# A change to a kernel

A Trainium2 kernel in raw Bass. Each change is traced through the code before it is run; then its result is given, and at the end why.

## The kernel

This version passes the check below. Parts that the changes do not touch are left out, as marked.

~~~python
from contextlib import ExitStack
import numpy as np
import concourse.bass as bass
from concourse import mybir
F32 = mybir.dt.float32
F32R = mybir.dt.float32r
I32 = mybir.dt.int32
ALU = mybir.AluOpType
ACT = mybir.ActivationFunctionType
AX = mybir.AxisListType
P = 128
BIG = -1.0e30
# ... lines 13 to 15 left out
def wait_past(eng, sem, count):
    if isinstance(count, int) and count <= 0:
        return
    eng.wait_ge(sem, count)
class Chain:
    def __init__(self, sem, per_batch):
        self.sem, self.per_batch, self.n = sem, per_batch, 0
# ... lines 23 to 30 left out
def build(nc, x, condB_zX, condB_zY, condB_zR, itok_B_0_2, itok_B_0_7, itok_B_0_6,
          L1_W1, L1_b1, L1_v, L2_w, L2_b, L3_dw, L3_db, L3_uw, L3_ub, L3_g, L3_b, out):
    B, S, D = x.shape
    A = L1_W1.shape[1]
    NJ = S // P
    KD = D // P
    NC = NJ // 2
    NSUB, NPROF = L2_w.shape[0], L3_dw.shape[0]
    assert A == P and NJ == 8 and KD == 4
    HALF = S // 2
    NB = NJ * NJ
    MASK = P + NB + NJ
    YB, XB, OB = 3, 2, 4
    EDGE = 32
    with ExitStack() as ctx:
        def sb(name, shape, dt=F32):
            return ctx.enter_context(nc.sbuf_tensor(name, shape, dt))
        def ps(name, cols):
            return ctx.enter_context(nc.psum_tensor(name, [P, cols], F32))
        def sem(name):
            return ctx.enter_context(nc.semaphore(name))
        ident = sb("ident", [P, P])
        masks = sb("masks", [P, 3, MASK])
        ones = sb("ones", [P, P])
        v_col = sb("v_col", [P, 1])
        b1_col = sb("b1_col", [P, 1])
        w1 = sb("w1", [P, KD, A])
        raw3 = sb("raw3", [P, 3, B])
        iota_i = sb("iota_i", [P, NJ], I32)
        table = sb("table", [P, TABLE, B])
        xn = sb("xn", [P, NC, 2, D + 2])
        xu = sb("xu", [P, NC, 2, D])
        xd = sb("xd", [P, 2, 2, D])
        mask = sb("mask", [P, MASK])
        pn = sb("pn", [P, S])
        th_pt = sb("th_pt", [P, NJ, P + 1])
        th, pt = th_pt[:, :, :].rearrange("p j l -> p (j l)")[:, 0:S], th_pt
        alb = sb("alb", [P, S])
        filler = pn[:, 0:512]
        small = sb("small", [P, 344])
        prod = sb("prod", [P, 2, NJ, NJ])
        x2f = sb("x2f", [P, 2, S])
        x1, x1t, x2h, x2l = [], [], [], []
        for q in range(2):
            with nc.sbuf_tensor(f"x1t{q}", [P, KD, S], F32) as a:
                x1t.append(a)
            x2l.append(sb(f"x2l{q}", [P, KD, S], F32R))
            with nc.sbuf_tensor(f"x1{q}", [P, KD, NJ, P], F32) as a:
                x1.append(a)
            x2h.append(sb(f"x2h{q}", [P, KD, S], F32R))
        wn_wd = sb("wn_wd", [P, KD + 1, D])
        wn = wn_wd[:, 0:KD, :]
        wd = wn_wd[:, KD, :].rearrange("p (k a) -> p k a", a=P)
        w_diagonal = wn_wd[:, :, :].rearrange("p k h -> p (k h)").rearrange("p (k h) -> p k h", h=D + P)[:, :, 0:P]
        wth = sb("wth", [P, KD, D], F32R)
        wtl = sb("wtl", [P, KD, D], F32R)
        vh = sb("vh", [P, KD, P], F32R)
        vl = sb("vl", [P, KD, P], F32R)
        wu = sb("wu", [P, D])
        wuh = sb("wuh", [P, 2, D], F32R)
        wul = sb("wul", [P, 2, D], F32R)
# ... lines 92 to 97 stand in the diff
        up_row = sb("up_row", [P, D])
        zf = x2f[:, 0, :]
        zh = sb("zh", [P, S], F32R)
        zl = sb("zl", [P, S], F32R)
        x3 = sb("x3", [P, XB, D])
        o_sb = sb("o_sb", [P, OB, D])
        strip = o_sb[:, 0, 0:P + 2]
        beside = o_sb[:, 0, 2 * P:3 * P]
        sides = o_sb[:, 0, 3 * P:4 * P]
        ends_f = o_sb[0:2 * EDGE, 1:3, :].rearrange("p i (j m) -> p (i j) m", m=P)
        edges = o_sb[0:EDGE, 3, :]
        ends = zh[0:2 * EDGE, :].rearrange("p (j m) -> p j m", m=P)
        edge_parts = zl[0:2 * EDGE, 0:D]
        edges_y = x3[0:EDGE, 0, :]
        square0 = x2f[:, :, :].rearrange("p i (j d) -> p i j d", j=2)
        stats = sb("stats", [P, OB, 6])
        mv = sb("mv", [P, OB, 2])
        norm = sb("norm", [P, 2 * OB + 2])
        ve, rstd = norm[:, 0:OB], norm[:, OB:2 * OB]
        minus_half, carrier = norm[:, 2 * OB:2 * OB + 1], norm[:, 2 * OB + 1:2 * OB + 2]
        ys = [ps(f"y{i}", D) for i in range(YB)]
        NF = 5
        front_ps = ctx.enter_context(nc.psum_tensor("front_ps", [P, NF, 512], F32))
        pair_a = front_ps[:, 0:2, :].rearrange("p b n -> p (b n)")
        pair_b = front_ps[:, 2:4, :].rearrange("p b n -> p (b n)")
        cbank = front_ps[:, 4, :]
        hidden_ps = (cbank, pair_a[:, 0:512])
        scalars = pair_a[:, 0:3 * B]
        row_ps = [ys[0][:, :], ys[1][:, :], ys[2][:, :], cbank] * 2
        W_PARTS = ((0, 1), (2,), (3,))
        w_ps = (pair_b, cbank, pair_a[:, 0:D])
        w0_ps = (ys[0], ys[1], ys[2], ys[0])
        def w_parts(n):
            return 3 * n + (1 if n else 0)
        SN, ZG = cbank[:, 0:NJ], cbank[:, NJ:2 * NJ]
        BZ = pair_a[:, 512:513]
        GROUPS = ((0, 3), (3, 6), (6, 8))
        GROUP_BANK = ((0, 1, 2), (3, 4, 2))
        GROUP_ORDER = (2, 0, 1)
        NG = len(GROUPS)
        off = [0]
        def cols(n):
            off[0] += n
            return small[:, off[0] - n:off[0]]
        MI = cols(NJ)
        MDIAG, MCAR, M, NEGM = cols(NJ), cols(NJ), cols(NJ), cols(NJ)
        KM = cols(NB)
        ARG = cols(2 * NJ + NB)
        EX = cols(2 * NJ + NB)
        E_ROW, KAP, ALH = EX[:, 0:NJ], EX[:, NJ:NJ + NB], EX[:, NJ + NB:]
        ZD, CC, ZT, RZ, AL = cols(NJ), cols((KD + 1) * NJ), cols(NJ), cols(NJ), cols(NJ)
        ZT2 = cols(NJ)
        const_in = sem("const_in")
        scalars_in = sem("scalars_in")
        ends_made = sem("ends_made")
        edges_in = sem("edges_in")
        strip_made = sem("strip_made")
        beside_made = sem("beside_made")
        rows_summed = sem("rows_summed")
        rows_taken = sem("rows_taken")
        const_made = sem("const_made")
        table_made = sem("table_made")
        edges_clear = sem("edges_clear")
        edges_scaled = sem("edges_scaled")
        edges_split = sem("edges_split")
        sides_made = sem("sides_made")
        ends_ready = sem("ends_ready")
        rows_seeded = sem("rows_seeded")
        sides_added = sem("sides_added")
        squared = sem("squared")
        rows_filled = sem("rows_filled")
        ones_made = sem("ones_made")
        scalars_ps = sem("scalars_ps")
        products_made = sem("products_made")
        carry_made = sem("carry_made")
        wt_loaded = sem("wt_loaded")
        wn_loaded = sem("wn_loaded")
        row_loaded = sem("row_loaded")
        start_ready = sem("start_ready")
        rest_ready = sem("rest_ready")
        mask_loaded = sem("mask_loaded")
        up_loaded = sem("up_loaded")
        halo = sem("halo")
        c_done = sem("c_done")
        pool_a = sem("pool_a")
        scaled_rows = sem("scaled_rows")
        around = sem("around")
        own_done = sem("own_done")
        l0_done = sem("l0_done")
        xt_ps = sem("xt_ps")
        x1t_ready = sem("x1t_ready")
        h_ps = sem("h_ps")
        th_ready = sem("th_ready")
        sc_ps = sem("sc_ps")
        sn_ps = sem("sn_ps")
        sb_read = sem("sb_read")
        arg_ready = sem("arg_ready")
        ex_ready = sem("ex_ready")
        negm_ready = sem("negm_ready")
        p_exp = sem("p_exp")
        g_ps = sem("g_ps")
        cc_ready = sem("cc_ready")
        al_ready = sem("al_ready")
        pn_ready = sem("pn_ready")
        al_ps = sem("al_ps")
        pt_ps = sem("pt_ps")
        alb_ready = sem("alb_ready")
        pt_ready = sem("pt_ready")
        p_mm = sem("p_mm")
        x2s = sem("x2s")
        x2h_ready = sem("x2h_ready")
        x2l_ready = sem("x2l_ready")
        wn_ready = sem("wn_ready")
        v_ps = sem("v_ps")
# ... lines 212 to 217 stand in the diff
        banks_cleared = sem("banks_cleared")
        wtl_ready = sem("wtl_ready")
        wuh_ready = sem("wuh_ready")
        wul_ready = sem("wul_ready")
        g_loaded = [sem(f"g_loaded{q}") for q in range(2)]
        z_ps = sem("z_ps")
        zf_ready = sem("zf_ready")
        zl_ready = sem("zl_ready")
        y_ps = sem("y_ps")
        y_seeded = sem("y_seeded")
        x3_ready = sem("x3_ready")
        u_ps = sem("u_ps")
        y_free = sem("y_free")
        last_sum = sem("last_sum")
        last_stored = [sem(f"last_stored{i}") for i in range(OB)]
        mv_ready = sem("mv_ready")
        ve_ready = sem("ve_ready")
        rstd_ready = sem("rstd_ready")
        scaled = sem("scaled")
        dve_front = sem("dve_front")
        dve_back = sem("dve_back")
        dve_setup = sem("dve_setup")
        pool_own = sem("pool_own")
        x_loaded = [sem(f"x_loaded{c}") for c in range(NC)]
        above_loaded = [sem(f"above_loaded{c}") for c in range(NC)]
        below_added = [sem(f"below_added{c}") for c in range(NC)]
        base_stored = [sem(f"base_stored{i}") for i in range(XB)]
        stored = [sem(f"stored{i}") for i in range(OB)]
        LAST, FIRST_LAST = B - 1, 2
        CONST_DMAS, SCALAR_DMAS, EDGE_DMAS, CONST_MADE = 3, 3, 4, 3
        ABOVE_DMAS = [4] + [1] * (NC - 1)
        BELOW_DMAS = [1] * (NC - 1) + [4]
        def bank(b, t):
            return ys[(NJ * b + t) % YB]
        def half(h):
            return slice(h * HALF, (h + 1) * HALF)
        def blk(j):
            return slice(j * P, (j + 1) * P)
        def run(opening, first, steady, last):
            opening()
            first()
            for b in range(B - 2):
                steady(b, b + 1, b + 2, 1 - b % 2)
            steady(B - 2, B - 1, None, 1)
            last()
        def scalar(which, n):
            return table[:, which, n:n + 1]
        block = ctx.enter_context(nc.Block())
        @block.sync
        def _(sp):
            def col(a):
                return a.rearrange("(p o) -> p o", o=1)
            def load_first(c):
                r0 = c * 2 * P
                sp.dma_start(xn[:, c, :, 1:D + 1], x[0:1, r0:r0 + 2 * P, :].rearrange(
                    "b (j p) d -> p (b j) d", p=P)).then_inc(x_loaded[c], 16)
            def load_constants():
                sp.dma_start(w1[:, :, :], L1_W1.rearrange("(k p) a -> p k a", p=P)).then_inc(const_in, 16)
                sp.dma_start(b1_col[:, :], col(L1_b1)).then_inc(const_in, 16)
                sp.dma_start(v_col[:, :], col(L1_v)).then_inc(const_in, 16)
            def load_above(n, c):
# ... lines 279 to 323 left out
            def load_linear(n):
                subject, profile, _ = tokens[n]
                wait_past(sp, wt_ps, w_parts(n))
                wait_past(sp, bz_ps, n)
                sp.dma_start(wn, L2_w[bass.ds(subject, 1), :, :].rearrange(
                    "s (k p) h -> p (s k) h", p=P)).then_inc(wn_loaded, 16)
                sp.dma_start(wd, L3_dw[bass.ds(profile, 1), :, :].rearrange(
                    "s (k p) h -> p (s k) h", p=P)).then_inc(wt_loaded, 16)
                sp.dma_start(b_col[:, :], L2_b[bass.ds(subject, 1), :].rearrange(
                    "s (k p) -> p (s k)", p=P), allow_slow_non_contiguous=True).then_inc(wt_loaded, 16)
                wait_past(sp, bz_ready, n)
                sp.dma_start(bd_col[:, :], L3_db[bass.ds(profile, 1), :].rearrange("s p -> p s")
                             ).then_inc(wt_loaded, 16)
# ... lines 337 to 396 left out
        def _(pool):
# ... lines 398 to 420 left out
            def constants():
# ... lines 422 to 433 left out
                link(pool.tensor_scalar(count[1], count[0], -1.0, float(S + 1), ALU.mult, ALU.add))
                pool.memset(count[2], float(S - 1)).then_inc(const_made, 1)
                pool.memset(minus_half[:, :], -0.5).then_inc(const_made, 1)
            def add_below(m, c):
                r0, size = c * 2 * P, 2 * P
                pool.wait_ge(above_loaded[c], 16 * ABOVE_DMAS[c] * m)
                def add(dst, lo, hi):
# ... lines 441 to 445 left out
                    pool.dma_start(dst, src, accum_op=ALU.add).then_inc(below_added[c], 16)
                if c == NC - 1:
                    add(xu[:, c, 0, :], r0 + 1, r0 + 1 + P)
                    add(xu[0:112, c, 1, :], r0 + P + 1, r0 + P + 113)
                    add(xu[112:P - 1, c, 1, :], r0 + P + 113, S)
                    add(xu[P - 1:P, c, 1, :], S - 2, S - 1)
                else:
                    add(xu[:, c, :, :], r0 + 1, r0 + 1 + size)
            def left_and_right(m, c):
                pool.wait_ge(halo, NC * m + c + 1)
                wait_past(pool, l0_done, NC * m + c - 1)
                pool.tensor_tensor(xd[:, c % 2, :, :], xn[:, c, :, 0:D], xn[:, c, :, 2:D + 2],
                                   ALU.add).then_inc(pool_a, 1)
            def start_sum(n):
                pool.wait_ge(row_loaded, 48 * n + 48)
                row = start_row[:, n % 2, :]
                pool.tensor_tensor(row, row, up_row[:, :], ALU.add).then_inc(start_ready, 1)
# ... lines 463 to 471 left out
            def finish(b, t):
                pool.wait_ge(scaled, NJ * b + t + 1)
                pool.wait_ge(base_stored[t % XB], 16 * (NJ // XB * b + t // XB) + 32)
                pool.dma_start(out[bass.ds(b, 1), blk(t), :].rearrange("b p d -> p (b d)"),
                               o_sb[:, t % OB, :], accum_op=ALU.add).then_inc(stored[t % OB], 16)
# ... lines 477 to 560 left out
        def _(pe):
            mm = pe.matmul
            def split_product(dst, parts, first, last):
                for q, (lhs, rhs) in enumerate(parts):
                    ins = mm(dst, lhs, rhs, start=first and q == 0, stop=last and q == len(parts) - 1,
# ... lines 566 to 570 left out
                pe.wait_ge(l0_done, NC * n + c + 1)
                wait_past(pe, *((wtl_ready, w_parts(n) - 2), (wtl_ready, w_parts(n)), (x1t_ready, NC * n + 1),
                                (x1t_ready, NC * n + 2))[c])
                if n == 1 and c == 1:
                    pe.wait_ge(zf_ready, 4)
                pair = (pair_b, pair_a)[c % 2]
                for k in range(KD):
                    for j in range(2):
                        ins = pe.transpose(pair[:, k * 2 * P + j * P:k * 2 * P + (j + 1) * P],
                                           x1[q][:, k, 2 * c + j, :], ident[:, :])
                ins.then_inc(xt_ps, 1)
            def fill(bank):
                pe.wait_ge(edges_clear, 1)
                mm(bank, filler[:, 0:P], filler, start=True, stop=True).then_inc(rows_filled, 1)
            def keep_warm():
                pe.wait_ge(edges_clear, 1)
                mm(pair_b[:, 0:512], filler[:, 0:P], filler, start=True, stop=True)
            def spread_scalars():
                pe.wait_ge(scalars_in, 16 * SCALAR_DMAS)
                pe.wait_ge(ones_made, 1)
                mm(scalars, ones[0:1, :], raw3[0:1, :, :].rearrange("p q b -> p (q b)"), start=True, stop=True
                   ).then_inc(scalars_ps, 1)
            def sum_sides(t):
                pe.wait_ge(rows_seeded, t + 1)
                if t == 0:
                    pe.wait_ge(sides_made, 1)
                mm(row_ps[t], sides, xn[:, t // 2, t % 2, 1:D + 1], start=False, stop=False, skip_group_check=True)
            def sum_ends(t):
                if t == 0:
                    pe.wait_ge(ends_ready, 1)
                    pe.wait_ge(edges_split, 2)
                mm(row_ps[t], ends[:, t, :], edge_parts, start=False, stop=True, skip_group_check=True
                   ).then_inc(rows_summed, 1)
            def score_hidden(n, q, h):
                pe.wait_ge(x1t_ready, NC * n + 2 * h + 2)
                if n == 0:
                    pe.wait_ge(const_in, 16 * CONST_DMAS)
                    pe.wait_ge(rows_taken, NJ)
                if h == 0:
                    wait_past(pe, x2s, KD * NG * n)
                    wait_past(pe, wtl_ready, w_parts(n) - 1)
                for k in range(KD):
                    ins = mm(hidden_ps[h], w1[:, k, :], x1t[q][:, k, half(h)],
                             start=k == 0, stop=k == KD - 1)
                ins.then_inc(h_ps, 1)
            def spread_scores(n, h):
                pe.wait_ge(th_ready, 2 * n + h + 1)
                pe.wait_ge(x1t_ready, NC * n + 3)
                mm(pair_b[:, half(h)], v_col[:, 0:1].to_broadcast([P, P]), th[:, half(h)], start=True, stop=True
                   ).then_inc(sc_ps, 1)
            def scores_by_row(n):
                pe.wait_ge(th_ready, 2 * n + 2)
                for j in range(NJ):
                    ins = mm(SN[:, j:j + 1], th[:, blk(j)], v_col[:, :], start=True, stop=True)
                ins.then_inc(sn_ps, 1)
            def down_through_w(n):
                pe.wait_ge(wn_ready, n + 1)
                pe.wait_ge(wt_loaded, 48 * n + 48)
                pe.wait_ge(th_ready, 2 * n + 2)
                for hb in range(KD):
                    for ob in range(KD):
# ... lines 632 to 640 stand in the diff
                pe.wait_ge(ex_ready, n + 1)
                mm(ZG, ones[:, :], E_ROW, start=True, stop=True).then_inc(g_ps, 1)
            def transpose_w(n, part):
                if part == 0:
                    pe.wait_ge(x2s, KD * NG * (n + 1))
                for hb in W_PARTS[part]:
                    if hb == 3:
                        pe.wait_ge(zf_ready, 4 * n + 4)
                    for ob in range(KD):
                        ins = pe.transpose(w_ps[part][:, (hb - W_PARTS[part][0]) * D + ob * P:
                                                      (hb - W_PARTS[part][0]) * D + (ob + 1) * P],
                                           wn[:, ob, blk(hb)], ident[:, :])
                ins.then_inc(wt_ps, 1)
            def transpose_first_w(hb):
                pe.wait_ge(wn_ready, 1)
                pe.wait_ge(rows_taken, NJ)
                if hb == 3:
                    pe.wait_ge(wtl_ready, 1)
                for ob in range(KD):
                    ins = pe.transpose(w0_ps[hb][:, blk(ob)], wn[:, ob, blk(hb)], ident[:, :])
                ins.then_inc(wt_ps, 1)
            def clear_banks():
                pe.wait_ge(wtl_ready, 4)
                for t in range(YB):
                    ins = mm(ys[t][:, :], ends[0:1, 3, :], zh[0:1, 0:D], start=True, stop=True)
                ins.then_inc(banks_cleared, 1)
            def transpose_p(n, h):
                pe.wait_ge(pn_ready, 2 * n + h + 1)
                pe.wait_ge(vl_ready, n + 1)
                pe.wait_ge(bz_ready, n + 1)
                for j in range(4 * h, 4 * h + 4):
                    ins = pe.transpose(pair_a[:, blk(j)], pn[:, blk(j)], ident[:, :])
                ins.then_inc(pt_ps, 1)
            def transpose_alpha(n):
                pe.wait_ge(al_ready, n + 1)
                pe.wait_ge(sb_read, 2 * n + 2)
                for j in range(NJ):
                    ins = pe.transpose(pair_b[:, blk(j)], AL[:, j:j + 1].to_broadcast([P, P]), ident[:, :])
                ins.then_inc(al_ps, 1)
            def pool_blocks(n, q, k, groups):
                for g in groups:
                    j0, j1 = GROUPS[g]
                    last = [NG * u + GROUP_ORDER.index(v) for u in range(k) for v in range(NG)
                            if GROUP_BANK[u % 2][v] == GROUP_BANK[k % 2][g]]
                    if last:
                        pe.wait_ge(x2s, KD * NG * n + max(last) + 1)
                    elif k == 0 and g < 2:
                        pe.wait_ge(pt_ready, 2 * n + g + 1)
                    else:
                        pe.wait_ge(alb_ready, n + 1)
                        pe.wait_ge(pt_ready, 2 * n + 2)
                    for j in range(j0, j1):
                        o = (j - j0) * (P + 1)
                        ins = mm(front_ps[:, GROUP_BANK[k % 2][g], o:o + P + 1], x1[q][:, k, j, :],
                                 pt[:, j, :], start=True, stop=True)
                if g == NG - 1:
                    ins.then_inc(p_mm, 1)
            def adapter_down(n, q):
                pe.wait_ge(x2s, KD * NG * n + 3 * NG)
                pe.wait_ge(vl_ready, n + 1)
                for h, ks in ((0, (0, 1, 2)), (1, (0, 1, 2)), (0, (3,)), (1, (3,))):
# ... lines 702 to 1143 left out
        def _(dve):
# ... lines 1145 to 1148 left out
            def clear_tiles():
                dve.memset(filler, 0.0).then_inc(edges_clear, 1)
                dve.memset(edges, 0.0).then_inc(edges_clear, 1)
                dve.memset(ones[:, :], 1.0).then_inc(ones_made, 1)
                dve.memset(ends_f, 0.0).then_inc(edges_clear, 1)
                dve.wait_ge(strip_made, 1)
                dve.tensor_tensor(beside, strip[:, 0:P], strip[:, 2:P + 2],
                                  ALU.add).then_inc(beside_made, 1)
            def write_table():
# ... lines 1158 to 1160 left out
                    ins.then_inc(dve_setup, 1)
                    dve.wait_ge(dve_setup, made[0])
                dve.wait_ge(scalars_ps, 1)
                zx, zy, zr = (scalars[:, q * B:(q + 1) * B] for q in range(3))
                link(dve.tensor_copy(table[:, Z_X:Z_Y + 1, :], scalars[:, 0:2 * B].rearrange("p (q b) -> p q b", b=B)))
                link(dve.tensor_scalar(table[:, MINUS_R, :], zr, -1.0, None, ALU.mult))
                centre = table[:, CENTRE, :]
                link(dve.tensor_scalar(centre, zx, -2.0, 1.0, ALU.mult, ALU.add))
                link(dve.scalar_tensor_tensor(out=centre, in0=zy, scalar=-2.0, in1=centre,
                                              op0=ALU.mult, op1=ALU.add))
                dve.tensor_tensor(centre, centre, zr, ALU.add).then_inc(table_made, 1)
                dve.wait_ge(table_made, 1)
            def make_sides():
                dve.wait_ge(beside_made, 1)
                dve.tensor_scalar(beside, beside, scalar(Z_Y, 0), None, ALU.mult).then_inc(beside_made, 1)
                dve.wait_ge(beside_made, 2)
                dve.scalar_tensor_tensor(out=sides, in0=strip[:, 1:P + 1], scalar=scalar(CENTRE, 0),
                                         in1=beside, op0=ALU.mult, op1=ALU.add).then_inc(sides_made, 1)
            def make_ends():
                dve.wait_ge(ends_made, 1)
                dve.tensor_copy(ends, ends_f).then_inc(ends_ready, 1)
            def split_edges():
                dve.wait_ge(edges_scaled, 1)
                dve.wait_ge(edges_split, 1)
                dve.tensor_tensor(edge_parts[EDGE:2 * EDGE, :], edges_y, edge_parts[0:EDGE, :].bitcast(F32),
                                  ALU.subtract).then_inc(edges_split, 1)
            def add_sides(c):
                dve.wait_ge(halo, c + 1)
                wait_past(dve, rows_seeded, 2 * c - 2)
                dve.tensor_tensor(xd[:, c % 2, :, :], xn[:, c, :, 0:D], xn[:, c, :, 2:D + 2],
                                  ALU.add).then_inc(sides_added, 1)
            def add_around(m, c):
                dve.wait_ge(scaled_rows, NC * (m - 1) + c + 1)
                dve.wait_ge(pool_a, NC * (m - 1) + c + 1)
                dve.scalar_tensor_tensor(out=xu[:, c, :, :], in0=xd[:, c % 2, :, :], scalar=scalar(Z_X, m),
                                         in1=xu[:, c, :, :], op0=ALU.mult, op1=ALU.add
                                         ).then_inc(around, 1)
            def first_diffuse(q, c):
                dve.wait_ge(squared, c + 1)
                for j in range(2):
                    dve.wait_ge(rows_summed, 2 * c + j + 1)
                    ins = dve.scalar_tensor_tensor(
                        out=x1[q][:, :, 2 * c + j, :], in0=square0[:, c % 2, j, :].rearrange("p (k i) -> p k i", i=P),
                        scalar=scalar(MINUS_R, 0), in1=row_ps[2 * c + j].rearrange("p (k i) -> p k i", i=P),
                        op0=ALU.mult, op1=ALU.add)
                    ins.then_inc(rows_taken, 1)
                dve.wait_ge(rows_taken, 2 * c + 2)
                dve.sem_inc(l0_done, 1)
            def times_x(m, c):
                dve.wait_ge(c_done, NC * (m - 1) + c + 1)
                dve.tensor_tensor(xd[:, c % 2, :, :], xd[:, c % 2, :, :], xn[:, c, :, 1:D + 1],
                                  ALU.mult).then_inc(own_done, 1)
            def diffuse(m, q, c):
                dve.wait_ge(own_done, NC * (m - 1) + c + 1)
                wait_past(dve, y_ps, NJ * (m - 2) + 2 * c + 2)
                dve.tensor_tensor(x1[q][:, :, 2 * c:2 * c + 2, :].rearrange("p k j i -> p j k i"),
                                  xd[:, c % 2, :, :].rearrange("p j (k i) -> p j k i", i=P),
                                  xu[:, c, :, :].rearrange("p j (k i) -> p j k i", i=P),
                                  ALU.add).then_inc(l0_done, 1)
            def add_identity(n):
                if n == 0:
                    dve.wait_ge(const_made, 1)
# ... lines 1223 to 1228 stand in the diff
                wait_past(dve, pt_ps, 2 * n)
                spread = pair_b[:, half(h)].rearrange("p (j l) -> p j l", l=P)
                own_mask = mask[:, 0:P].rearrange("p (o l) -> p o l", o=1).to_broadcast([P, NJ // 2, P])
                dve.wait_ge(sc_ps, 2 * n + h + 1)
                if h == 0:
                    front.start()
                front.mark(dve.tensor_tensor(pn[:, half(h)].rearrange("p (j l) -> p j l", l=P),
                                             spread, own_mask, ALU.add))
                dve.tensor_reduce(MI[:, 4 * h:4 * h + 4], spread, AX.X, ALU.max).then_inc(sb_read, 1)
            def maxima(n):
                front.wait(dve, n)
                front.mark(dve.tensor_reduce(MDIAG, pn[:, :].rearrange("p (j l) -> p j l", l=P),
                                             AX.X, ALU.max))
                dve.wait_ge(sb_read, 2 * n + 2)
                mi_all = MI.rearrange("p (o i) -> p o i", o=1).to_broadcast([P, NJ, NJ])
                front.mark(dve.tensor_tensor(by_j(KM), by_j(mask[:, P:P + NB]), mi_all, ALU.add))
                front.wait(dve, n)
                front.mark(dve.tensor_reduce(MCAR, by_j(KM), AX.X, ALU.max))
                dve.wait_ge(sn_ps, n + 1)
                front.mark(dve.tensor_tensor(ARG[:, 0:NJ], SN, MI, ALU.subtract))
                front.wait(dve, n)
                front.mark(dve.tensor_tensor(M, MDIAG, MCAR, ALU.max))
                mcar_all = MCAR.rearrange("p (j o) -> p j o", o=1).to_broadcast([P, NJ, NJ])
                front.mark(dve.tensor_tensor(by_j(ARG[:, NJ:NJ + NB]), by_j(KM), mcar_all, ALU.subtract))
                front.wait(dve, n)
                wait_past(dve, p_exp, n)
                dve.tensor_scalar(NEGM, M, -1.0, None, ALU.mult).then_inc(negm_ready, 1)
                dve.tensor_tensor(ARG[:, NJ + NB:], MCAR, M, ALU.subtract).then_inc(arg_ready, 1)
            def rest_v(n):
                dve.wait_ge(vh_ready, n + 1)
                dve.tensor_tensor(vl[:, :, :], pair_a[:, 0:KD * P].rearrange("p (k q) -> p k q", k=KD),
                                  vh[:, :, :].bitcast(F32), ALU.subtract).then_inc(vl_ready, 1)
            def block_weights(n):
                dve.wait_ge(g_ps, n + 1)
                dve.wait_ge(ex_ready, n + 1)
                front.mark(dve.tensor_tensor(prod[:, 0, :, :], ZG.rearrange("p (o i) -> p o i", o=1
                                             ).to_broadcast([P, NJ, NJ]), by_j(KAP), ALU.mult))
                front.wait(dve, n)
                dve.tensor_reduce(CC[:, 0:NJ], prod[:, 0, :, :], AX.X, ALU.add).then_inc(cc_ready, 1)
            def row_weights(n):
                dve.wait_ge(cc_ready, n + 1)
                front.mark(dve.tensor_tensor(ZT, ALH, CC[:, 0:NJ], ALU.mult))
                dve.wait_ge(p_exp, n + 1)
                front.wait(dve, n)
                front.mark(dve.tensor_tensor(ZT2, ZT, ZD, ALU.add))
                front.wait(dve, n)
                front.mark(dve.tensor_tensor(ZT, ZT2, mask[:, P + NB:MASK], ALU.mult))
                front.wait(dve, n)
                front.mark(dve.reciprocal(RZ, ZT))
                front.wait(dve, n)
                wait_past(dve, al_ps, n)
                dve.tensor_tensor(AL, ALH, RZ, ALU.mult).then_inc(al_ready, 1)
            def probabilities(n, h):
                for j in range(4 * h, 4 * h + 4):
                    ins = dve.scalar_tensor_tensor(out=pn[:, blk(j)], in0=pn[:, blk(j)],
                                                   scalar=RZ[:, j:j + 1], in1=ident[:, :],
                                                   op0=ALU.mult, op1=ALU.add)
                ins.then_inc(pn_ready, 1)
            def adapter_bias(n):
                dve.wait_ge(wt_loaded, 48 * n + 48)
                dve.wait_ge(bz_ps, n + 1)
                wait_past(dve, zf_ready, 4 * n)
                dve.tensor_tensor(bz[:, :], BZ, bd_col[:, :], ALU.add).then_inc(bz_ready, 1)
# ... lines 1292 to 1300 left out
            def carry_products(n, k):
                dve.wait_ge(p_mm, KD * n + k + 1)
                for g, (j0, j1) in enumerate(GROUPS):
                    sums = front_ps[:, GROUP_BANK[k % 2][g], 0:(j1 - j0) * (P + 1)].rearrange(
                        "p (o i c) -> p o i c", o=1, c=P + 1)[:, :, :, P]
                    ins = dve.tensor_tensor(prod[:, k % 2, :, j0:j1], sums.to_broadcast([P, NJ, j1 - j0]),
                                            by_j(KAP)[:, :, j0:j1], ALU.mult)
# ... lines 1308 to 1310 left out
            def carry_sums(n, k):
                dve.wait_ge(products_made, KD * n + k + 1)
                dve.tensor_reduce(carry(k), prod[:, k % 2, :, :], AX.X, ALU.add).then_inc(carry_made, 1)
            def add_carry(n, k, g):
# ... lines 1315 to 1318 left out
                        dve.wait_ge(alb_ready, n + 1)
                        wait_past(dve, zl_ready, 2 * n)
                    dve.wait_ge(carry_made, KD * n + k + 1)
                j0, j1 = GROUPS[g]
                for j in range(j0, j1):
                    o = (j - j0) * (P + 1)
                    ins = dve.scalar_tensor_tensor(
                        out=x2f[:, k % 2, blk(j)], in0=alb[:, blk(j)], scalar=carry(k)[:, j:j + 1],
                        in1=front_ps[:, GROUP_BANK[k % 2][g], o:o + P], op0=ALU.mult, op1=ALU.add)
                ins.then_inc(x2s, 1)
            def rest_z(n, h):
                dve.wait_ge(zf_ready, 4 * n + 2 * h + 2)
                dve.tensor_tensor(zl[:, half(h)], zf[:, half(h)], zh[:, half(h)].bitcast(F32),
                                  ALU.subtract).then_inc(zl_ready, 1)
            def moments(b, t):
                r = t % OB
                if t == 0:
                    back.start()
                dve.wait_ge(u_ps, NJ * b + t + 1)
                back.mark(dve.bn_stats(stats[:, r, :], bank(b, t)[:, :]))
                back.wait(dve, b)
                dve.memset(carrier[:, :], 0.0)
                dve.bn_aggr(mv[:, r, :], stats[:, r, :]).then_inc(mv_ready, 1)
                dve.wait_ge(mv_ready, NJ * b + t + 1)
                if isinstance(b, int) and b == LAST and t - OB >= FIRST_LAST:
                    dve.wait_ge(last_stored[t % OB], 16)
                else:
                    dve.wait_ge(stored[t % OB], 16 * (NJ // OB * b + t // OB) + 16)
                dve.tensor_scalar(ve[:, r:r + 1], mv[:, r, 1:2], EPS, None, ALU.add).then_inc(ve_ready, 1)
            def subtract_mean(b, q, t):
                dve.wait_ge(g_loaded[b % 2], 16 * (b // 2) + 16)
                dve.scalar_tensor_tensor(out=o_sb[:, t % OB, :], in0=bank(b, t)[:, :],
                                         scalar=mv[:, t % OB, 0:1], in1=g_row[:, q, :],
                                         op0=ALU.subtract, op1=ALU.mult).then_inc(y_free, 1)
            def keep_x3(b, t):
                dve.wait_ge(rest_ready, b + 1)
                dve.wait_ge(y_ps, NJ * b + t + 1)
                if b == LAST and t - XB >= FIRST_LAST:
                    dve.wait_ge(last_sum, t - XB - FIRST_LAST + 1)
                else:
                    dve.wait_ge(base_stored[t % XB], 16 * (NJ // XB * b + t // XB) + 16)
                dve.tensor_tensor(x3[:, t % XB, :], bank(b, t)[:, :], rest_row[:, b % 2, :],
                                  ALU.add).then_inc(x3_ready, 1)
            def sum_last(t):
                dve.wait_ge(rstd_ready, NJ * LAST + t + 1)
                dve.wait_ge(x3_ready, NJ * LAST + t + 1)
                dve.wait_ge(y_free, NJ * LAST + t + 1)
                o = o_sb[:, t % OB, :]
                dve.scalar_tensor_tensor(out=o, in0=o, scalar=rstd[:, t % OB:t % OB + 1], in1=x3[:, t % XB, :],
                                         op0=ALU.mult, op1=ALU.add).then_inc(last_sum, 1)
            def opening():
                write_table()
                add_sides(0)
                make_ends()
                make_sides()
                add_sides(1)
                split_edges()
                add_sides(2)
                first_diffuse(0, 0)
                first_diffuse(0, 1)
                add_sides(3)
# ... lines 1380 to 1385 stand in the diff
                maxima(0)
                rest_first_w(0)
                block_weights(0)
                rest_first_w(1)
                rest_first_w(2)
                row_weights(0)
                probabilities(0, 0)
                rest_v(0)
                adapter_bias(0)
                add_around(1, 0)
                probabilities(0, 1)
                add_around(1, 1)
                times_x(1, 0)
                diffuse(1, 1, 0)
                carry_products(0, 0)
                carry_sums(0, 0)
                add_carry(0, 0, 2)
                add_carry(0, 0, 0)
                add_carry(0, 0, 1)
                carry_products(0, 1)
                carry_sums(0, 1)
                add_carry(0, 1, 2)
                add_carry(0, 1, 0)
                add_carry(0, 1, 1)
                carry_products(0, 2)
                carry_sums(0, 2)
                rest_first_w(3)
                add_carry(0, 2, 2)
                add_carry(0, 2, 0)
                add_carry(0, 2, 1)
                carry_products(0, 3)
                carry_sums(0, 3)
                add_carry(0, 3, 2)
                add_carry(0, 3, 0)
                add_carry(0, 3, 1)
                times_x(1, 1)
                diffuse(1, 1, 1)
                add_around(1, 2)
                keep_x3(0, 0)
                add_around(1, 3)
                times_x(1, 2)
                diffuse(1, 1, 2)
                rest_z(0, 0)
                keep_x3(0, 1)
                times_x(1, 3)
                diffuse(1, 1, 3)
                rest_z(0, 1)
# ... lines 1433 to 1438 stand in the diff
                maxima(n)
                moments(b, 1)
                block_weights(n)
                subtract_mean(b, 1 - q, 1)
                keep_x3(b, 2)
                row_weights(n)
                adapter_bias(n)
                rest_v(n)
                probabilities(n, 0)
                probabilities(n, 1)
                keep_x3(b, 3)
                moments(b, 2)
                subtract_mean(b, 1 - q, 2)
                moments(b, 3)
                subtract_mean(b, 1 - q, 3)
                carry_products(n, 0)
                carry_sums(n, 0)
                add_carry(n, 0, 2)
                add_carry(n, 0, 0)
                carry_products(n, 1)
                add_carry(n, 0, 1)
                carry_sums(n, 1)
                if m is not None:
                    add_around(m, 0)
                add_carry(n, 1, 2)
                keep_x3(b, 4)
                add_carry(n, 1, 0)
                add_carry(n, 1, 1)
                carry_products(n, 2)
                if m is not None:
                    times_x(m, 0)
                carry_sums(n, 2)
                moments(b, 4)
                add_carry(n, 2, 2)
                if m is not None:
                    diffuse(m, 1 - q, 0)
                subtract_mean(b, 1 - q, 4)
                carry_products(n, 3)
                keep_x3(b, 5)
                add_carry(n, 2, 0)
                carry_sums(n, 3)
                add_carry(n, 2, 1)
                add_carry(n, 3, 2)
                add_carry(n, 3, 0)
                add_carry(n, 3, 1)
                keep_x3(b, 6)
                moments(b, 5)
                if m is not None:
                    add_around(m, 1)
                rest_w(n, 0)
                keep_x3(b, 7)
                subtract_mean(b, 1 - q, 5)
                if m is not None:
                    times_x(m, 1)
                moments(b, 6)
                if m is not None:
                    add_around(m, 2)
                subtract_mean(b, 1 - q, 6)
                if m is not None:
                    diffuse(m, 1 - q, 1)
                rest_w(n, 1)
                rest_w(n, 2)
                moments(b, 7)
                subtract_mean(b, 1 - q, 7)
                if m is not None:
                    times_x(m, 2)
                    add_around(m, 3)
                    diffuse(m, 1 - q, 2)
                keep_x3(n, 0)
                if m is not None:
                    times_x(m, 3)
                    diffuse(m, 1 - q, 3)
                rest_z(n, 0)
                keep_x3(n, 1)
                moments(n, 0)
# ... lines 1514 to 1519 stand in the diff
                    mask_scores(m, 1)
            def last():
                moments(LAST, 1)
                subtract_mean(LAST, 1, 1)
                keep_x3(LAST, 2)
                keep_x3(LAST, 3)
                moments(LAST, 2)
                subtract_mean(LAST, 1, 2)
                sum_last(2)
                keep_x3(LAST, 4)
                moments(LAST, 3)
                subtract_mean(LAST, 1, 3)
                sum_last(3)
                keep_x3(LAST, 5)
                moments(LAST, 4)
                subtract_mean(LAST, 1, 4)
                sum_last(4)
                keep_x3(LAST, 6)
                moments(LAST, 5)
                subtract_mean(LAST, 1, 5)
                moments(LAST, 6)
                sum_last(5)
                subtract_mean(LAST, 1, 6)
                keep_x3(LAST, 7)
                sum_last(6)
                moments(LAST, 7)
                subtract_mean(LAST, 1, 7)
                sum_last(7)
            for slot in range(XB):
                dve.sem_inc(base_stored[slot], 16)
            clear_tiles()
            run(opening, first, steady, last)
_INS = ["x", "condB_zX", "condB_zY", "condB_zR", "itok_B_0_2", "itok_B_0_7", "itok_B_0_6",
        "L1_cond_W1", "L1_cond_b1", "L1_cond_v", "L2_cond_weight", "L2_cond_bias", "L3_cond_down_w",
        "L3_cond_down_b", "L3_cond_up_w", "L3_cond_up_b", "L3_cond_ln_g", "L3_cond_ln_b"]
def kernel(**inputs):
    import concourse.bacc as bacc
    from concourse.bass_utils import run_bass_kernel_spmd
    nc = bacc.Bacc("TRN2", target_bir_lowering=False, num_devices=1)
    arrays, args = {}, []
    for name in _INS:
        a = np.ascontiguousarray(inputs[name])
        arrays[f"in_{name}"] = a
        args.append(nc.dram_tensor(f"in_{name}", a.shape, mybir.dt.from_np(a.dtype),
                                   kind="ExternalInput").ap())
    out = nc.dram_tensor("out_0", inputs["x"].shape, F32, kind="ExternalOutput").ap()
    build(nc, *args, out)
    return run_bass_kernel_spmd(nc, [arrays], core_ids=[0]).results[0]["out_0"]
~~~

## The check

Each version is built for the chip and then run in the instruction-level simulator with its race detector on. The run must end, and the outputs must be finite and agree with the reference within bounds. A version can fail by a data race, a semaphore race, a deadlock, NaN or inf, wrong values, a read of memory that it has not written, or a refusal by the build. The simulator fills memory that was never written with NaN and refuses most reads of bytes that still belong to an earlier tile. The race detector takes semaphore waits and drains, with what follows from them, as order. Queue order serves between TensorE's matmuls and transposes, except in the row-tile case below; on another engine it does not order a compute instruction's write after an earlier compute instruction's read, whatever the distance. It also counts as data races, when nothing orders them, two engines on one PSUM bank and 32-partition quadrant, reads included; two matmuls from different row tiles of one tiling mode into one bank and quadrant; and two Pool instructions in which different Q7 cores both read or both write the same 16 partitions, the cores being counted from each operand's start partition. A wait on an engine's compute instruction covers its earlier compute instructions. Most reads of SBUF or PSUM bytes last written under another tensor's name are refused, padding included.

## Change 1, to the kernel above

~~~diff
--- before.py
+++ after.py
@@ -92,6 +92,7 @@
         b_col = sb("b_col", [P, KD])
         bd_col = sb("bd_col", [P, 1])
         bz = sb("bz", [P, 1])
+        down_b = sb("down_b", [P, P])
         g_row = sb("g_row", [P, 2, D])
         start_row = sb("start_row", [P, 2, D])
         rest_row = sb("rest_row", [P, 2, D])
@@ -212,6 +213,7 @@
         vh_ready = sem("vh_ready")
         vl_ready = sem("vl_ready")
         bz_ps = sem("bz_ps")
+        down_b_made = sem("down_b_made")
         bz_ready = sem("bz_ready")
         wt_ps = sem("wt_ps")
         wth_ready = sem("wth_ready")
@@ -632,9 +634,8 @@
                         ins = mm(pair_a[:, blk(hb)], wn[:, ob, blk(hb)], wd[:, ob, :],
                                  start=ob == 0, stop=ob == KD - 1)
                 ins.then_inc(v_ps, 1)
-                for ob in range(KD):
-                    ins = mm(BZ, wd[:, ob, :], b_col[:, ob:ob + 1], start=ob == 0, stop=ob == KD - 1)
-                ins.then_inc(bz_ps, 1)
+                pe.wait_ge(down_b_made, KD * n + KD)
+                mm(BZ, down_b[:, :], ones[:, 0:1], start=True, stop=True).then_inc(bz_ps, 1)
             def block_sums(n):
                 if n == 0:
                     pe.wait_ge(const_made, CONST_MADE)
@@ -1223,6 +1224,14 @@
                 dve.wait_ge(wn_loaded, 16 * n + 16)
                 ident_all = ident[:, :].rearrange("p (o h) -> p o h", o=1).to_broadcast([P, KD, P])
                 dve.tensor_tensor(w_diagonal, w_diagonal, ident_all, ALU.add).then_inc(wn_ready, 1)
+            def weigh_down(n):
+                dve.wait_ge(wt_loaded, 48 * n + 48)
+                wait_past(dve, bz_ps, n)
+                dve.tensor_scalar(down_b[:, :], wd[:, 0, :], b_col[:, 0:1], None, ALU.mult).then_inc(down_b_made, 1)
+                for ob in range(1, KD):
+                    dve.wait_ge(down_b_made, KD * n + ob)
+                    dve.scalar_tensor_tensor(out=down_b[:, :], in0=wd[:, ob, :], scalar=b_col[:, ob:ob + 1],
+                                             in1=down_b[:, :], op0=ALU.mult, op1=ALU.add).then_inc(down_b_made, 1)
             def mask_scores(n, h):
                 if h == 0:
                     dve.wait_ge(mask_loaded, 16 * n + 16)
@@ -1380,6 +1389,7 @@
                 first_diffuse(0, 2)
                 first_diffuse(0, 3)
                 add_identity(0)
+                weigh_down(0)
                 mask_scores(0, 0)
                 mask_scores(0, 1)
             def first():
@@ -1433,6 +1443,7 @@
                 moments(0, 0)
                 subtract_mean(0, 0, 0)
                 add_identity(1)
+                weigh_down(1)
                 mask_scores(1, 0)
                 mask_scores(1, 1)
             def steady(b, n, m, q):
@@ -1514,6 +1525,7 @@
                 subtract_mean(n, q, 0)
                 if m is not None:
                     add_identity(m)
+                    weigh_down(m)
                 rest_z(n, 1)
                 if m is not None:
                     mask_scores(m, 0)
~~~

### Trace

1. Hunks in order.
   - Hunk 1 adds SBUF tensor `down_b` [P, P] fp32, 512 bytes per partition.
   - Hunk 2 adds semaphore `down_b_made`.
   - Hunk 3, in `down_through_w` on TensorE, replaces four accumulating matmuls into `BZ` (`wd[:, ob, :]`, `b_col[:, ob:ob+1]`) by a wait on `down_b_made` and one matmul of `down_b` with `ones[:, 0:1]`. `bz_ps` is still incremented once.
   - Hunk 4 adds `weigh_down(n)` on VectorE: one `tensor_scalar` and three `scalar_tensor_tensor`, reading `wd` and `b_col` and writing `down_b`.
   - Hunks 5 to 7 call it after `add_identity(0)`, `add_identity(1)` and `add_identity(m)`.

2. Space for hunk 1. D = 512 and S = 1024, so MASK = 128+64+8 = 200.
   - From `ident` through `iota_i`, without `raw3`: 512+2400+512+8+2048+32 = 5512.
   - `xn` 16448, `xu` 16384, `xd` 8192, `mask` 800, `pn` 4096, `th_pt` 4128, `alb` 4096, `small` 1376, `prod` 512, `x2f` 8192: running total 69736.
   - The four `x2l`/`x2h` tensors share bytes with `x1t`/`x1` and add 65536: 135272.
   - `wn_wd` 10240, `wth` and `wtl` 16384, `vh` and `vl` 4096, `wu` 2048, `wuh` and `wul` 8192, the three small columns 24: 176256.
   - The three [P, 2, D] rows 12288, `up_row` 2048, `zh` and `zl` 8192, `x3` 4096, `o_sb` 8192, stats, mv and norm 168: 211240.
   - `down_b` makes 211752. If slots round to 32 bytes, about 152 more.
   - `raw3` is 12·B bytes, and `table` is 4·TABLE·B with TABLE in left-out lines; four named rows give 16·B.

   The Trainium skill's SBUF page leaves about 208 KiB, 212992 bytes. Roughly 1,000 bytes minus 28·B remain, so it fits for B up to about 30. B is not printed, so this place stays slightly open.

3. Does the new allocation move aliased bytes? The `x1t`/`x2l` and `x1`/`x2h` pairs are allocated before `down_b`, so their sharing is untouched. `down_b` is held by `ctx` to the end and shares with nothing.

4. Semaphores: the printed names come to over a hundred with the lists, under the 256 on the core, of which some are reserved. One more is harmless.

5. Is the arithmetic the same? The old result was BZ[a] = Σ_ob Σ_p wd[p,ob,a]·b_col[p,ob]. Now down_b[p,a] = Σ_ob wd[p,ob,a]·b_col[p,ob], and `mm(BZ, down_b[:, :], ones[:, 0:1], ...)` forms Σ_p down_b[p,a]·1. Output shape [128, 1] is what `BZ = pair_a[:, 512:513]` holds. The sums are fp32 on both engines, and only the addition order and the rounding differ.

6. Operand legality. `b_col[:, 0:1]` is a [P, 1] fp32 pointer scalar in SBUF. All inputs start at partition 0, so no two SBUF inputs start in different quadrants. `in1` and `out` of the later steps are the identical pattern, element for element. No Pool or PSUM operand appears in `weigh_down`. The matmul takes fp32 for both operands and writes fp32 PSUM.

7. Does VectorE read its own `down_b` too early? For n = 0: `tensor_scalar` raises `down_b_made` to 1; ob = 1 waits 1, raises to 2; ob = 2 waits 2, raises to 3; ob = 3 waits 3, raises to 4. For n = 1 the waits are 5, 6, 7 and the final value 8. For LAST they are 4·LAST+1 to 4·LAST+3. Each same-engine read-after-write, which the DRAIN alone would not make safe, has its semaphore.

8. TensorE waits `KD * n + KD`: 4, 8, and so on, exactly the fourth increment of batch n. All increments come from VectorE in order, so no other mix can meet that value. Batch n+1 increments only after `wait_past(dve, bz_ps, n)` with its own index, and the matmul that raises `bz_ps` follows the TensorE wait.

9. Is `down_b` overwritten while TensorE reads it? `weigh_down(1)` waits `bz_ps` ≥ 1, which the batch 0 matmul raises at completion. In steady, `weigh_down(m)` waits m, so the matmul of batch m-1 is complete. For n = 0 nothing was there before.

10. Who writes `wd` and `b_col` before the read? Three DMAs raise `wt_loaded` by 16 each, and `wait_ge(wt_loaded, 48 * n + 48)` needs all three in full. Could batch n+1's first DMAs fill the count early? They sit behind `wait_past(sp, bz_ps, n)` with their own n, and `bz_ps` for batch n needs both TensorE's `wt_loaded` wait and `down_b_made`. They cannot.

11. The old matmuls read `wd` and `b_col` on TensorE, and `bz_ps` released those buffers. Now VectorE reads them. Does `bz_ps` still release them? VectorE's fourth instruction raises `down_b_made` to 4n+4, its wait covers the earlier three, then the matmul raises `bz_ps`, then SP loads. The v matmuls that still read `wd` precede that matmul on TensorE. The chain covers every reader.

12. `add_identity(n)` writes `w_diagonal` just before. Its blocks start at 0, 640, 1280 and 1920 of a 2560-column row, each 128 long, ending at 2048, where `wd` begins. No overlap with the `wd` read.

13. `ones` on TensorE: written in `clear_tiles` on VectorE, ahead of `weigh_down(0)`; the `down_b_made` wait covers that memset for every batch.

14. Could a wait cycle form? For n = 0, SP's waits in `load_linear` are all passed over (`count <= 0`). For n = 1, `weigh_down(1)` needs the `bd_col` load, which waits `bz_ready` 1, raised by `adapter_bias(0)` earlier in `first`. In steady, `adapter_bias(n)` likewise precedes `weigh_down(m)` with m = n+1. `add_identity(m)` already waited for `wn`, which is issued after the `wt_ps` and `bz_ps` waits of the same `load_linear`; only DMAs and that `bz_ready` wait lie between. TensorE's `down_through_w(n)` waits on VectorE work placed before `mask_scores(n, 0)`, while `adapter_bias(n)` waits `bz_ps` n+1 later. The order runs one way. SP's placement of `load_linear(0)` is left out; nothing printed depends on it in reverse.

15. PSUM: `BZ` stays in bank 1 of `front_ps`, written later than before by the same engine, and still before `transpose_p`, which waits `bz_ready`. A single matmul with `start=True` clears and overwrites, so no stale partial sum is possible.

16. Weighing: the riskiest new access is VectorE's read of `wd` and `b_col` against the next batch's loads, closed by `pe.wait_ge(down_b_made, KD * n + KD)` ahead of the `bz_ps` increment on which SP waits. The narrow SBUF margin is the only residue. The forecast is that the version passes.

Verdict before the run: it passes the check (chance of passing: 90 in 100).

### Result

The version passed the check. It also gave the right result on a Trainium2 chip.

## Why change 1 passed

A near version deadlocked:

~~~text
DeadlockException: Deadlock detected!
simulate(): machine quiescent with 25 timeline(s) still parked — deadlock:
  core 0 I-1667: parked on SemWait { wait: SyncWait { sync_type: semaphore, id: 145, ant_name: Some("ex_ready"), wait_mode: sem_ge_imm, wait_value: Some(1), wait_reg: None }, receive_overhead_ns: 29 }
  core 0 I-184: parked on SemWait { wait: SyncWait { sync_type: semaphore, id: 126, ant_name: Some("start_ready"), wait_mode: sem_ge_imm, wait_value: Some(1), wait_reg: None }, receive_overhead_ns: 0 }
[cut]
~~~

From that version to this one:

~~~diff
--- before.py
+++ after.py
@@ -1226,5 +1226,5 @@
                 dve.tensor_tensor(w_diagonal, w_diagonal, ident_all, ALU.add).then_inc(wn_ready, 1)
             def weigh_down(n):
-                dve.wait_ge(wt_loaded, 64 * n + 64)
+                dve.wait_ge(wt_loaded, 48 * n + 48)
                 wait_past(dve, bz_ps, n)
                 dve.tensor_scalar(down_b[:, :], wd[:, 0, :], b_col[:, 0:1], None, ALU.mult).then_inc(down_b_made, 1)
~~~

The easiest place to break was the count in `weigh_down`. VectorE now reads `wd` and `b_col`, so it must wait for exactly the loads that `load_linear` has issued. Three DMAs raise `wt_loaded` by 16 each, since `wn` goes to `wn_loaded`. Batch n is therefore complete at 48 * n + 48, the count in `dve.wait_ge(wt_loaded, 48 * n + 48)`.

The near version waited for 64. For batch 0 only 48 can arrive: batch 1's loads stand behind `wait_past(sp, bz_ps, n)`. `bz_ps` needs `pe.wait_ge(down_b_made, KD * n + KD)`, and `down_b_made` needs VectorE to pass the wait. VectorE stops before `mask_scores(0, 0)`, so `maxima(0)` never raises `arg_ready`. The parked wait on `ex_ready` for 1 likely follows from that, and the one on `start_ready` is likely downstream too. The cut message does not show the `wt_loaded` wait.

Once the count is right, the new reader is also released correctly: the TensorE wait precedes the matmul that raises `bz_ps`, and SP overwrites `wd` only after that. The deciding rule comes from the code: a wait must be reachable from increments that do not depend on it. That each DMA counts 16 is also a skill page's rule.

The trace in hindsight. The forecast was right. Step 10 decided it: it counted three DMAs of 16 against `48 * n + 48`. Steps 11 and 14 closed the release of the buffers and the wait cycle. The byte sum in step 2 recounts to 211240, then 211752 with `down_b`, and the waits in step 7 recount to 5, 6, 7 with 8 at the end. Step 2 rested on left-out lines for TABLE and on an unprinted B; the pass settles that the tensors fit. Step 14 rested on the unseen placement of `load_linear(0)`; the pass settles that no deadlock arises. The chip run also gave the right result.

To carry over. When a reader of DMA-loaded buffers moves to another engine, count the DMAs that raise the awaited semaphore and check that the wait needs none of the next batch's loads, since those loads may themselves depend on that same wait, as they do here. Then check that the semaphore releasing the buffers still follows the new reader.
